# A change to a kernel

A Trainium2 kernel in raw Bass. Each change is traced through the code before it is run; then its result is given, and at the end why.

## The inputs

From the reference program:

~~~python
kernel_name = 'mk_flamingo_gated_d1_seqx_r8_8afc83'
~~~

The reference program's inputs, by name, type and shape:

~~~text
x: float32 [32, 56, 128]
ctx_1024: float32 [32, 1500, 128]
g_xattn: float32 [1]
g_ffn: float32 [1]
L0_xattn_Wq: float32 [128, 128]
L0_xattn_bq: float32 [128]
L0_xattn_Wk: float32 [128, 128]
L0_xattn_bk: float32 [128]
L0_xattn_Wv: float32 [128, 128]
L0_xattn_bv: float32 [128]
L0_xattn_Wo: float32 [128, 128]
L0_xattn_bo: float32 [128]
L0_ffn_router_w: float32 [160, 128]
L0_ffn_expert_bias: float32 [160]
L0_ffn_w_gate: float32 [160, 64, 128]
L0_ffn_w_down: float32 [160, 128, 64]
L0_ffn_w_gate_shared: float32 [64, 128]
L0_ffn_w_down_shared: float32 [128, 64]
~~~

## The kernel

This version passes the check below. Parts that the changes do not touch are left out, as marked.

~~~python
import concourse.bass as bass
from concourse import mybir
from contextlib import ExitStack
def flamingo_gated_block(nc, x, ctx, g_xattn, g_ffn, Wq, bq, Wk, bk, Wv, bv, Wo, bo,
                         router_w, expert_bias, w_gate, w_down, w_gate_shared, w_down_shared, out):
    fp32 = mybir.dt.float32
    fp16 = mybir.dt.float16
    ALU = mybir.AluOpType
    ACT = mybir.ActivationFunctionType
    AX = mybir.AxisListType
    B, T, D = x.shape
    C = ctx.shape[1]
    H = 16
    d = D // H
    E, I, _ = w_gate.shape
    TOP_K = 8
    ROUTED_SCALE = 2.5
    EPS_LN = 1e-5
    EPS_TOPK = 1e-9
    QSCALE = float(d) ** -0.5
    N = B * T
    PT = 2 * T
    NP = B // 2
    HT = H * T
    KT = 12
    KP = C // KT
    NCH = 3
    CK = C // NCH
    TPC = KT // NCH
    MT = HT // 128
    HG = 4
    GC = HT // HG
    VG = 8
    VC = 3 * T
    VW = 3 * d + 1
    OC = 4 * T
    PR = 4
    NTC = 4
    TC = N // NTC
    PPC = NP // NTC
    EP = E // 2
    WPP = EP // (B // 2)
    WR = 4
    LAG = 3
    PREP = {0: (0, 1, 2), 1: (3, 4)}
    SPREAD_AT, OUT_AT, NEG_AT = 5, 9, KT - 1
# ... lines 47 to 54 stand in the diff
    PROB_AT, TOP_AT, COMB_AT = (B + 1, 3), (B + 1, 4), (B + 1, 8)
    COMBT_AT = {(B + 1, 11): 0, (B + 2, 0): 1, (B + 2, 1): 2}
    stk = ExitStack()
    with stk:
        def sb(name, shape, dt=fp32):
            return stk.enter_context(nc.sbuf_tensor(name, shape, dt))
        def sem(name):
            return stk.enter_context(nc.semaphore(name))
# ... lines 63 to 66 left out
        den_spread = sb("den_spread", [128, 128])
        ones_d = sb("ones_d", [D, PT])
        w_raw = sb("w_raw", [128, 4, D])
        wqT = sb("wqT", [D, D])
        woT = sb("woT", [D, D])
        wk_hi = sb("wk_hi", [D, D], fp16)
        wk_lo = sb("wk_lo", [D, D], fp16)
# ... lines 74 to 76 left out
        bqc = sb("bqc", [D, 1])
        bqs = sb("bqs", [D, 1])
        bkc = sb("bkc", [D, 1])
        bvc = sb("bvc", [D, 1])
# ... lines 81 to 85 left out
        xt = sb("xt", [PT, NP, D])
        xc = sb("xc", [PT, NP, D])
        stat = sb("stat", [PT, 5, NP])
        xnT = sb("xnT", [D, N])
        q_hi = sb("q_hi", [D, N], fp16)
        q_lo = sb("q_lo", [D, N], fp16)
        q_stk = sb("q_stk", [128, HG, N], fp16)
        ctx_in = sb("ctx_in", [128, 2, KT, D])
        ctx_parts = sb("ctx_parts", [128, NCH, 2, TPC, D], fp16)
        ctT = sb("ctT", [D, 2, NCH, 2, TPC, 128], fp16)
        kparts = sb("kparts", [D, 2, 2, C], fp16)
        k_stk = sb("k_stk", [128, 2, HG, C], fp16)
        v_sb = sb("v_sb", [128, 2, KT, VG, 32])
# ... lines 99 to 117 left out
        c_scratch = nc.dram_tensor("c_scratch", [EP, 2, N], fp32, kind="Internal").ap()
        w_scratch = nc.dram_tensor("w_scratch", [EP, 128, 4, 128], fp16, kind="Internal").ap()
        def flat(ap, pattern, dt=None):
            a = ap.rearrange(pattern)
            return a.bitcast(dt) if dt is not None else a
        k_words = flat(kparts[:, :, :, :], "p a b c -> p (a b c)", fp32)
# ... lines 124 to 130 stand in the diff
        prob = k_words[0:PT, 0:NP * E].rearrange("p (n e) -> p n e", e=E)
        c_words = flat(ctx_in[:, :, :, :], "p a b c -> p (a b c)")
        comb = c_words[0:PT, 0:NP * E].rearrange("p (n e) -> p n e", e=E)
# ... lines 134 to 142 left out
        s_act = t_words[:, 2 * N:2 * N + 4 * TC].bitcast(fp32).rearrange("p (a t) -> p a t", a=2)
        bank = [stk.enter_context(nc.psum_tensor(f"bank{i}", [128, 512], fp32)) for i in range(8)]
        ST = [bank[0], bank[1]]
        SM = [bank[2], bank[3], bank[7]]
# ... lines 147 to 152 stand in the diff
        TOKB = [KB, KB, KB, bank[2]]
# ... lines 154 to 160 stand in the diff
            nrm_done op_done x2_done w_hi_done w_lo_done
            xf_cp xh_cp xl_cp lg_mm lg_biased prob_done top_done comb_done cb_tr cb_cp c_stored
# ... lines 163 to 169 stand in the diff
         nrm_done, op_done, x2_done, w_hi_done, w_lo_done,
         xf_cp, xh_cp, xl_cp, lg_mm, lg_biased, prob_done, top_done, comb_done, cb_tr, cb_cp, c_stored,
         z_done, s_done, h_done, hh_done, hl_done, dn_done, y_cp, y_tr, fin_done, stored, dve_chain) = \
            [S[name] for name in names]
        ctx_here = [sem(f"ctx_here{i}") for i in range(2)]
        first_here = [sem(f"first_here{i}") for i in range(NCH)]
        pad_here = sem("pad_here")
        t_here = [sem(f"t_here{i}") for i in range(NCH)]
        kst_here = [sem(f"kst_here{i}") for i in range(2)]
        row_here = [sem(f"row_here{i}") for i in range(2)]
        w_here = [sem(f"w_here{i}") for i in range(WPP)]
        w_stored = [sem(f"w_stored{i}") for i in range(WPP)]
        c_here = [sem(f"c_here{i}") for i in range(WR)]
        ring_here = [sem(f"ring_here{i}") for i in range(WR)]
# ... lines 184 to 190 stand in the diff
        def num(hu):
            return hu[0] * 2 + hu[1]
        def on(step, n):
            return not isinstance(step[0], int) or 0 <= num(step) - n < B
# ... lines 195 to 202 stand in the diff
            if 4 in before:
                before[4]()
            with eng.Fori(2, loop_to // 2) as h:
                body((h, 0))
                body((h, 1))
            for s in range(loop_to, B + 3):
                body((s // 2, s % 2))
        def aside(step, k, *stages):
            for at, stage in stages:
                if isinstance(step[0], int) and (num(step), k) == at:
                    stage()
        def chunks_at(k, place):
            i = 2 * k + place
            return [i] if i < MT * NCH else []
        def tile_at(step, k, late):
            j = k - LAG - late
# ... lines 219 to 250 stand in the diff
                for n, g in enumerate((g_xattn, g_ffn)):
                    sp.dma_start(g_raw[:, n:n + 1], row(g).to_broadcast([PT, 1])).then_inc(small_in, 16)
                sp.dma_start(sh_raw[0:I, 0, :], w_gate_shared).then_inc(late_in, 16)
                sp.dma_start(sh_raw[:, 1, 0:I], w_down_shared).then_inc(late_in, 16)
# ... lines 255 to 263 stand in the diff
                          .then_inc(here, 16)
            def transpose_ctx(u, c, split, used):
                sp.wait_ge(pad_here, 32)
                sp.wait_ge(split_lo, split)
                if used is not None:
                    sp.wait_ge(vp_done, used)
                sp.dma_start_transpose(ctT[:, u, c, :, :, :].rearrange("p s j c -> p (s j) c"),
# ... lines 271 to 298 stand in the diff
                    h, u = back(step, 1)
                    b = num((h, u))
                    read, made = (b - 1) * (2 * KT), b * NCH + NCH
                    if not isinstance(h, int):
                        read, made = sp.to_reg(read), sp.to_reg(made)
                    until(sp, st_done, read)
                    sp.wait_ge(k_lo_done, made)
# ... lines 306 to 318 left out
                if isinstance(step[0], int) and num(step) in REST_ROWS_AT:
                    stack_queries(1, NTC, REST_ROWS_AT[num(step)], q_rest_rows)
                if on(step, 1):
                    u = back(step, 1)[1]
                    b = num(back(step, 1))
                    sp.wait_ge(qst_made, b + 1)
# ... lines 325 to 331 stand in the diff
                sp.dma_start_transpose(w_ring[:, n, :, :], w_scratch[n].rearrange("p b c -> p (b c)")).then_inc(ring_here[n], 16)
            def weights_of(n, q, t0=0, t1=N):
                for a in range(2):
                    src = c_scratch[n:n + 1, a, t0:t1] if isinstance(n, int) else \
# ... lines 336 to 364 left out
        def _(pool):
            made = [0]
            def const(ins):
                made[0] += 1
                ins.then_inc(consts, 1)
                pool.wait_ge(consts, made[0])
            const(pool.memset(ident[:, :], 0.0))
            const(pool.affine_select(out=ident[:, :], in_=ident[:, :], compare_op=ALU.not_equal, fill=1.0,
                                     base=0, pattern=[[-1, 128]], channel_multiplier=1))
            assert made[0] == IDENT
            def load_pair(h, i):
                for a in range(2):
                    pool.dma_start(w_in[a::2, i, 0, :], gate_pairs[bass.ds(h * WPP + i, 1), a].rearrange("a p c -> p (a c)"))\
                        .then_inc(w_here[i], 16)
                pool.dma_start(w_in[:, i, 1, :].rearrange("p (e c) -> p e c", e=2),
                               down_pairs[bass.ds(h * WPP + i, 1)].rearrange("a h e c -> h (a e) c"))\
                    .then_inc(w_here[i], 16)
            const(pool.memset(head_mask[:, :], 1.0))
            const(pool.affine_select(out=head_mask[:, :], in_=head_mask[:, :], compare_op=ALU.is_ge, fill=0.0,
                                     base=0, pattern=[[-d, H]], channel_multiplier=1))
            const(pool.affine_select(out=head_mask[:, :], in_=head_mask[:, :], compare_op=ALU.is_ge, fill=0.0,
                                     base=d - 1, pattern=[[d, H]], channel_multiplier=-1))
# ... lines 387 to 411 stand in the diff
                    split = pool.to_reg(split)
                pool.tensor_copy(ctx_parts[:, c, 0, :, :], ctx_in[:, u, j, :]).then_inc(split_hi, 1)
                pool.wait_ge(split_hi, split)
                pool.tensor_tensor(ctx_parts[:, c, 1, :, :], ctx_in[:, u, j, :], ctx_parts[:, c, 0, :, :],
                                   ALU.subtract).then_inc(split_lo, 1)
            def expert_pairs(step, pairs):
                h, u = step
                for i in pairs:
                    pool.wait_ge(w_here[i], h * 48 + 48)
                    if not isinstance(h, int) or h > 0:
                        pool.wait_ge(w_stored[i], h * 16)
                    split = h * WPP + (i + 1)
                    if not isinstance(split, int):
                        split = pool.to_reg(split)
                    down = w_in[:, i, 1, :].rearrange("p (e m) -> p e m", e=2)
                    hi, lo = (w_out[:, i, n, :].rearrange("p (m e) -> p e m", e=2) for n in (2, 3))
                    pool.tensor_copy(w_out[:, i, 0, :], w_in[:, i, 0, :])
                    pool.tensor_copy(hi, down).then_inc(w_hi_done, 1)
                    pool.wait_ge(w_hi_done, split)
                    pool.tensor_tensor(w_out[:, i, 1, :], w_in[:, i, 0, :], w_out[:, i, 0, :], ALU.subtract)
                    pool.tensor_tensor(lo, down, hi, ALU.subtract).then_inc(w_lo_done, 1)
                    pool.wait_ge(w_lo_done, h * WPP + (i + 1))
                    pool.dma_start(w_scratch[bass.ds(h * WPP + i, 1)].rearrange("a p b c -> p (a b) c"), w_out[:, i, :, :])\
                        .then_inc(w_stored[i], 16)
                    if not isinstance(h, int) or h + 1 < B // 2:
                        load_pair(h + 1, i)
            def first_rows():
                pool.wait_ge(q_rows, QROWS)
            def all_rows():
                pool.wait_ge(q_hi_done, NTC)
                pool.wait_ge(q_rest_rows, QROWS)
            def add_constant():
                pool.wait_ge(constant_made, 1)
                pool.wait_ge(ln_sub, 2)
                pool.tensor_tensor(xt[:, :, :], xt[:, :, :], bo_b[:, :].unsqueeze(1).to_broadcast([PT, NP, D]),
                                   ALU.add).then_inc(pre_done, 1)
# ... lines 448 to 455 stand in the diff
                    h, u = step
                    b = num(step)
                    until(pool, sm_done, (b - 1) * (MT * NCH))
                    pool.tensor_tensor(q_blk[:, u, :, :],
# ... lines 460 to 479 stand in the diff
                    until(pool, st_done, (b - 1) * (2 * KT))
                    for g in range(HG):
                        last = pool.tensor_tensor(q_st[0:96, u, g, :, :],
# ... lines 483 to 489 stand in the diff
                act.wait_ge(ln_sub, n)
                act.activation(sq, xc[:, p0:p1, :], ACT.Square).then_inc(ln_sq, 1)
            def load_root_table(n, sq, some):
                act.activation(sq[:, 0, 0:1], some, ACT.Sqrt).then_inc(table_loaded, 1)
                act.wait_ge(table_loaded, 1 if n == 1 else 2)
            def root(n, p0, p1):
                act.wait_ge(ln_var, n)
                act.activation(stat[:, 3, p0:p1], stat[:, 2, p0:p1], ACT.Sqrt).then_inc(ln_root, 1)
# ... lines 498 to 521 stand in the diff
                act.wait_ge(cv_mm, 1)
                act.wait_ge(sh_tr, 3)
# ... lines 524 to 530 stand in the diff
                    for f in range(2):
                        if there:
                            b = num(bt)
                            act.wait_ge(st_done, b * (2 * KT) + (2 * j + f + 1))
# ... lines 535 to 539 left out
                            evacuate(step, k - 1)
                    if k == 0 and on(step, 2):
# ... lines 542 to 550 stand in the diff
                          *((at, lambda c=c: weights_out(c)) for at, c in COMBT_AT.items()))
            def tokens(c):
                act.wait_ge(xn_tr, NTC + c + 1)
                if c == 0:
                    act.wait_ge(qblk_made, B)
                act.activation(q_hi[:, c * TC:(c + 1) * TC], TOKB[c][:, 0:TC], ACT.Copy).then_inc(xh_cp, 1)
            def sigmoid(n, p0, p1):
                act.wait_ge(lg_biased, (p1 + 2) // 3)
# ... lines 559 to 578 left out
            def evacuate(step, k):
# ... lines 580 to 586 left out
                if k >= 0 and on(step, 0):
# ... lines 588 to 590 left out
                    if k % TPC == 2:
                        act.wait_ge(kp_done, b * NCH + (c + 1))
                        if c == 0:
                            until(act, sm_done, (b - 1) * (MT * NCH))
                            if not isinstance(h, int) or h > 0:
# ... lines 596 to 602 stand in the diff
            tokens(NTC - 1)
            sigmoid(2, *LATE)
            for t in range(NTC):
                act.wait_ge(z_done, t + 1)
                act.activation(h_f[0:I, t, :], ZB[t][0:I, 0:TC], ACT.Silu).then_inc(s_done, 1)
                act.wait_ge(s_done, t + 1)
                act.activation(h_hi[0:I, t, :], h_f[0:I, t, :], ACT.Copy).then_inc(hh_done, 1)
# ... lines 610 to 638 left out
        def _(dve):
            v = nc.vector
            chained = [0]
            def link(ins):
                chained[0] += 1
                ins.then_inc(dve_chain, 1)
                dve.wait_ge(dve_chain, chained[0])
            v.memset(wo_m[:, :, :], 0.0).then_inc(o_cleared, 1)
            v.memset(ones_d[:, :], 1.0).then_inc(o_cleared, 1)
            def centre(p0, p1):
                link(v.reduce_sum(stat[:, 0, p0:p1], xt[:, p0:p1, :], axis=AX.X))
                link(v.tensor_scalar(stat[:, 1, p0:p1], stat[:, 0, p0:p1], -1.0 / D, None, ALU.mult))
                v.tensor_tensor(xc[:, p0:p1, :], xt[:, p0:p1, :],
                                stat[:, 1, p0:p1].unsqueeze(2).to_broadcast([PT, p1 - p0, D]),
                                ALU.add).then_inc(ln_sub, 1)
            def variance(n, sq, p0, p1):
                dve.wait_ge(ln_sq, n)
                link(v.reduce_sum(stat[:, 0, p0:p1], sq, axis=AX.X))
                v.tensor_scalar(stat[:, 2, p0:p1], stat[:, 0, p0:p1], 1.0 / D, EPS_LN, ALU.mult, ALU.add)\
                    .then_inc(ln_var, 1)
            def scale(n, p0, p1):
                dve.wait_ge(ln_root, n)
                link(v.reciprocal(stat[:, 4, p0:p1], stat[:, 3, p0:p1]))
                v.tensor_tensor(xc[:, p0:p1, :], xc[:, p0:p1, :],
                                stat[:, 4, p0:p1].unsqueeze(2).to_broadcast([PT, p1 - p0, D]),
                                ALU.mult).then_inc(ln_done, 1)
# ... lines 665 to 675 stand in the diff
            for n, (lo, hi) in enumerate(((wk_lo, wk_hi), (wv_lo, wv_hi))):
# ... lines 677 to 690 stand in the diff
                dve.wait_ge(sh_cp, 3)
                link(v.tensor_tensor(bo_b[:, :], SH[0:PT, I + D + E:I + 2 * D + E], bo_b[:, :], ALU.add))
                dve.wait_ge(gates_made, 1)
                v.tensor_scalar(bo_b[:, :], bo_b[:, :], tg[:, 0:1], None, ALU.mult).then_inc(constant_made, 1)
                v.tensor_tensor(sg[:, 1, :], SH[:, 0:I], sg[:, 0, :], ALU.subtract).then_inc(sh_lo, 1)
# ... lines 696 to 704 left out
            def body(step):
                for k in range(KT):
# ... lines 707 to 711 left out
                    if on(step, 3) and k == LAG:
                        b = num(back(step, 3))
                        dve.wait_ge(pv_done, b * KT + KT)
# ... lines 715 to 718 left out
                    if on(step, 1) and k == NEG_AT - 1:
                        b = num(back(step, 1))
                        dve.wait_ge(sm_maxed, b * (MT * NCH) + MT * NCH)
# ... lines 722 to 729 stand in the diff
                          *((at, lambda c=c: tokens(c)) for at, c in TOKENS_AT.items()),
                          *((at, lambda g=g: biased(g)) for at, g in LOGITS_AT.items()),
# ... lines 732 to 786 left out
            def normalise(step):
# ... lines 788 to 791 left out
                v.reciprocal(rec[:, :], VB[:, 0:OC]).then_inc(rec_done, 1)
                dve.wait_ge(rec_done, b + 1)
                if u == 0:
# ... lines 795 to 801 stand in the diff
            scale(4, *LATE)
# ... lines 803 to 806 left out
            for t in range(NTC):
                dve.wait_ge(hh_done, t + 1)
                v.tensor_tensor(h_lo[0:I, t, :], h_f[0:I, t, :], h_hi[0:I, t, :], ALU.subtract).then_inc(hl_done, 1)
# ... lines 810 to 849 left out
        def _(pe):
            pe.wait_ge(consts, IDENT)
            pe.wait_ge(weights_in, 16 * 4)
            for n in range(4):
                pe.transpose(bank[n][:, 0:D], w_raw[:, n, :], ident[:, :]).then_inc(wp_tr, 1)
            def transpose_tokens(c, bank_c):
                for i in range(PPC):
                    last = pe.transpose(bank_c[:, i * PT:(i + 1) * PT], xc[:, c * PPC + i, :], ident[0:PT, 0:PT])
                last.then_inc(xn_tr, 1)
            pe.wait_ge(wp_cp, 4)
            pe.wait_ge(wp_lo, 2)
# ... lines 861 to 874 stand in the diff
                pe.transpose(SH[0:I, I:I + D], sh_raw[:, 1, 0:I], ident[:, :]).then_inc(sh_tr, 1)
                for a in range(2):
                    last = pe.transpose(SH[:, I + D + a * (E // 2):I + D + (a + 1) * (E // 2)], r_raw[:, a, :],
                                        ident[0:E // 2, 0:E // 2])
                last.then_inc(sh_tr, 1)
# ... lines 880 to 890 stand in the diff
                pe.wait_ge(constant_made, 1)
                pe.wait_ge(ob_cleared, 1)
            def rows_here():
                pe.wait_ge(wo_rows, 16 * H)
            def value_product(bt, j):
                h, u = bt
                b = num(bt)
                pe.wait_ge(exp_done, b * (2 * KT) + (2 * j + 2))
                if j % TPC == 0:
                    pe.wait_ge(v_copied, b * NCH + (j // TPC + 1))
                if j == 0:
                    until(pe, o_copied, b)
                for g in range(VG):
                    at, w = (0, VC) if g < 4 else (VC, T)
                    src = VC * g if g < 4 else 4 * VC + T * (g - 4)
                    last = pe.matmul(OB[32 * (g % 4):32 * (g % 4) + VW, at:at + w],
# ... lines 907 to 909 left out
            def scores(bt, j, f):
# ... lines 911 to 916 left out
                for g in (2 * f, 2 * f + 1):
                    last = pe.matmul(ST[f][0:KP, (g % 2) * GC:(g % 2 + 1) * GC],
                                     k_stk[0:97, u, g, j * KP:(j + 1) * KP],
                                     q_st[0:97, u, g, :, :].rearrange("p a t -> p (a t)"), start=True, stop=True)
                last.then_inc(st_done, 1)
            def maxima(step, i):
                u = back(step, 1)[1]
                b = num(back(step, 1))
                m, c = i // NCH, i % NCH
                if i == 0:
# ... lines 927 to 932 stand in the diff
                pe.matmul(SM[i % NSM][:, 0:CK], rows, kparts[:, u, 0, c * CK:(c + 1) * CK],
                          start=True, stop=True).then_inc(sm_done, 1)
            def body(step):
                for k in range(KT):
# ... lines 937 to 957 left out
                    if on(step, 1) and k % TPC == 3:
# ... lines 959 to 965 left out
                        for i in range(TPC):
                            for n, (part, w) in enumerate(((0, wv_hi), (0, wv_lo), (1, wv_hi))):
                                last = pe.matmul(VB[0:KP, i * D:(i + 1) * D], ctT[:, u, c, part, i, 0:KP],
                                                 w[:, :], start=(n == 0), stop=(n == 2))
                        last.then_inc(vp_done, 1)
                    if on(step, 3) and k == SPREAD_AT:
                        b = num(back(step, 3))
                        if on(step, 1):
                            pe.wait_ge(v_copied, num(back(step, 1)) * NCH + 1)
                        else:
                            pe.wait_ge(v_copied, B * NCH)
                            pe.wait_ge(x2_done, b // 2)
                        pe.wait_ge(o_copied, b + 1)
                        pe.matmul(VB[:, 0:OC], den_spread[:, :], o_raw[:, :], start=True, stop=True).then_inc(spread_done, 1)
                    if on(step, 3) and k == OUT_AT and back(step, 3)[1] == 1:
                        h = back(step, 3)[0]
                        if on(step, 1):
                            pe.wait_ge(v_copied, num(back(step, 1)) * NCH + 2)
                        pe.wait_ge(nrm_done, h * 2 + 2)
                        for n in range(4):
                            last = pe.matmul(VB[0:PT, 0:D], o_nrm[:, n, :, :].rearrange("p a t -> p (a t)"),
                                             wo_m[:, n, :], start=(n == 0), stop=(n == 3))
                        last.then_inc(op_done, 1)
                    if on(step, 1) and k == NEG_AT:
# ... lines 990 to 997 stand in the diff
            def tokens(c):
                if c == 0:
                    pe.wait_ge(ln_done, 3)
                    pe.wait_ge(k_lo_done, B * NCH)
                elif c < 3:
                    pe.wait_ge(xl_cp, c)
                else:
                    pe.wait_ge(ln_done, 4)
# ... lines 1006 to 1023 left out
            def weights_out(c):
# ... lines 1025 to 1031 left out
                for a in range(2):
                    for i in range(PPC):
                        last = pe.transpose(CTB[2 * c + a][0:EP, i * PT:(i + 1) * PT],
# ... lines 1035 to 1041 stand in the diff
            def shared_up(t):
                for i, (a, b) in enumerate(hilo):
                    last = pe.matmul(ZB[t][0:I, 0:TC], sg[:, a, :], xparts[b][:, t * TC:(t + 1) * TC],
                                     start=(i == 0), stop=(i == 2))
                last.then_inc(z_done, 1)
            def up(m, t, q):
                pe.wait_ge(s_done, m - (NTC - 1))
                for j, (a, b) in enumerate(hilo):
                    last = pe.matmul(ZB[t][:, 0:TC], w_ring[:, q, a, :], xparts[b][:, t * TC:(t + 1) * TC],
# ... lines 1051 to 1124 left out
~~~

## The check

Each version is built for the chip and then run in the instruction-level simulator with its race detector on. The run must end, and the outputs must be finite and agree with the reference within bounds. A version can fail by a data race, a semaphore race, a deadlock, NaN or inf, wrong values, a read of memory that it has not written, or a refusal by the build. The simulator fills memory that was never written with NaN and refuses most reads of bytes that still belong to an earlier tile.

## Change 1, to the kernel above

~~~diff
--- before.py
+++ after.py
@@ -47,8 +47,12 @@
     NSM = 3
     EARLY, LATE = (0, 12), (12, NP)
     FIRST, REST = (0, PPC), (PPC, NP)
-    CENTRE_REST_AT, VAR_REST_AT, SCALE_REST_AT, TOKENS_REST_AT, Q_REST_AT = (0, 3), (0, 4), (0, 5), (0, 7), (0, 9)
-    CONSTANT_AT, BANK_FREE_AT, ROWS_AT = (1, 11), (2, 1), (3, 11)
+    VAR_REST_AT, RSTD_REST_AT, SCALE_REST_AT = (1, 1), (1, 2), (1, 3)
+    TOKENS_REST_AT = {(1, 5): (1, 3), (1, 8): (3, 4)}
+    Q_REST_AT = {(1, 6): (1, 3), (1, 9): (3, 4)}
+    Q_HI_REST_AT = {(1, 7): (1, 3), (1, 10): (3, 4)}
+    Q_LO_REST_AT = {(1, 8): (1, 3), (1, 11): (3, 4)}
+    SHARED_AT, GATES_AT, CONSTANT_AT, QUERIES_FREE_AT, OUT_FREE_AT = (1, 11), (2, 0), (2, 3), (2, 1), (3, 1)
     CENTRE_AT, VAR_AT, SCALE_AT = (B, 0), (B, 2), (B, 3)
     TOKENS_AT = {(B, 5): 0, (B, 9): 1, (B + 1, 0): 2}
     LOGITS_AT = {(B + 1, 1): (0, 1), (B + 1, 2): (2, 3)}
@@ -124,7 +128,6 @@
         e_words = flat(p_exp[:, :, :], "p a b -> p (a b)")
         sq_rest = e_words[0:PT, 0:(NP - PPC) * D].rearrange("p (n c) -> p n c", c=D)
         sq_first = e_words[0:PT, (NP - PPC) * D:NP * D].rearrange("p (n c) -> p n c", c=D)
-        q_tmp = e_words[:, NP * D:NP * D + TC]
         sq_early = xnT[0:PT, 0:EARLY[1] * D].rearrange("p (n c) -> p n c", c=D)
         sq_late = flat(w_in[0:PT, :, :, :], "p a b c -> p (a b c)")[:, 0:(NP - LATE[0]) * D]\
             .rearrange("p (n c) -> p n c", c=D)
@@ -147,6 +150,7 @@
         OB = bank[4]
         KB = bank[5]
         VB = bank[6]
+        FKB = [KB, SM[2], SM[1]]
         SH = bank[4]
         YB = [bank[0], bank[1], bank[2], bank[3]]
         ZB = [bank[4], bank[5], bank[6], bank[7]]
@@ -154,7 +158,7 @@
         LGB = [bank[2], bank[3], bank[7], bank[5], bank[3], bank[0]]
         CTB = [bank[2], bank[3], bank[7], bank[5], bank[2], bank[3], bank[1], bank[2]]
         names = """consts weights_in bias_in small_in late_in x_in x_rest wp_tr wp_cp wp_lo
-            ln_sub ln_sq ln_var ln_root table_loaded ln_done xn_tr xn_cp bqs_made gates_made bv_made
+            ln_sub ln_sq ln_var ln_root rstd_made table_loaded ln_done xn_tr xn_cp bqs_made gates_made bv_made
             q_mm q_hi_done q_lo_done q_rows q_rest_rows k_ones ob_cleared wo_rows cv_mm constant_made pre_done sh_tr sh_cp sh_lo o_cleared
             split_hi split_lo kp_done k_hi_done k_lo_done vp_done v_copied qblk_made qst_made
             sm_done sm_maxed neg_made neg_tr neg_copied st_done exp_done pv_done o_copied rec_done spread_done
@@ -163,7 +167,7 @@
             z_done s_done h_done hh_done hl_done dn_done y_cp y_tr fin_done stored dve_chain""".split()
         S = {name: sem(name) for name in names}
         (consts, weights_in, bias_in, small_in, late_in, x_in, x_rest, wp_tr, wp_cp, wp_lo,
-         ln_sub, ln_sq, ln_var, ln_root, table_loaded, ln_done, xn_tr, xn_cp, bqs_made, gates_made, bv_made,
+         ln_sub, ln_sq, ln_var, ln_root, rstd_made, table_loaded, ln_done, xn_tr, xn_cp, bqs_made, gates_made, bv_made,
          q_mm, q_hi_done, q_lo_done, q_rows, q_rest_rows, k_ones, ob_cleared, wo_rows, cv_mm, constant_made, pre_done, sh_tr, sh_cp, sh_lo, o_cleared,
          split_hi, split_lo, kp_done, k_hi_done, k_lo_done, vp_done, v_copied, qblk_made, qst_made,
          sm_done, sm_maxed, neg_made, neg_tr, neg_copied, st_done, exp_done, pv_done, o_copied, rec_done, spread_done,
@@ -184,7 +188,9 @@
         IDENT, MASKS, K_ONES, V_ONES = 2, 11, 12, 14
         NSMALL = 4
         QROWS = 16 * 3 * HG
-        REST_ROWS_AT = {1: (0,), 2: (1,), 3: (2,)}
+        REST_ROWS_AT = {2: (0, 1), 3: (2,)}
+        QB = [bank[0], bank[0], bank[1], bank[0]]
+        CTX = 32
         def back(hu, n):
             v = hu[1] - n
             return (hu[0] + v // 2, v % 2)
@@ -195,8 +201,8 @@
         def until(eng, s, value):
             if not isinstance(value, int) or value > 0:
                 eng.wait_ge(s, value)
-        def attention(eng, body, loop_to=B, before={}):
-            for s in range(4):
+        def attention(eng, body, loop_to=B, before={}, first=0):
+            for s in range(first, 4):
                 if s in before:
                     before[s]()
                 body((s // 2, s % 2))
@@ -219,32 +225,27 @@
             return (j, back(step, 2), on(step, 2)) if j >= 0 else (j + KT, back(step, 3), on(step, 3))
         def row(ap):
             return ap.rearrange("(a n) -> a n", a=1)
+        def load_rows(eng, here, dst, src):
+            for p0, p1 in ((0, 112), (112, KP)):
+                eng.dma_start(dst[p0:p1], src[p0:p1]).then_inc(here, 16)
+        def load_x(eng, p0, p1, here):
+            for b in range(2):
+                eng.dma_start(xt[b * T:(b + 1) * T, p0:p1, :],
+                              x.rearrange("(n b) t c -> b t n c", b=2)[b, :, p0:p1, :]).then_inc(here, 16)
         gate_pairs = w_gate.rearrange("(n e) i h -> n e i h", e=2)
         down_pairs = w_down.rearrange("(n e) h i -> n h e i", e=2)
         block = stk.enter_context(nc.Block())
         @block.sync
         def _(sp):
-            def load_x(p0, p1, here):
-                for b in range(2):
-                    sp.dma_start(xt[b * T:(b + 1) * T, p0:p1, :],
-                                 x.rearrange("(n b) t c -> b t n c", b=2)[b, :, p0:p1, :]).then_inc(here, 16)
             def load_chunk(c):
                 j = slice(c * TPC, (c + 1) * TPC)
-                sp.dma_start(ctx_in[0:KP, 0, j, :], ctx[0].rearrange("(p j) c -> p j c", j=KT)[:, j, :])\
-                  .then_inc(first_here[c], 16)
-            load_x(*FIRST, x_in)
+                load_rows(sp, first_here[c], ctx_in[0:KP, 0, j, :], ctx[0].rearrange("(p j) c -> p j c", j=KT)[:, j, :])
+            load_x(sp, *FIRST, x_in)
+            load_chunk(0)
             for n, w in enumerate((Wq, Wk, Wv, Wo)):
                 sp.dma_start(w_raw[:, n, :], w).then_inc(weights_in, 16)
-            load_chunk(0)
-            for u in range(2):
-                sp.dma_start(ctx_in[KP:128, u, :, :], ctx[0].rearrange("(p j) c -> p j c", j=KT)[0:128 - KP, :, :])\
-                  .then_inc(pad_here, 16)
-            for dst, src in ((bqc, bq), (bkc, bk), (bvc, bv)):
-                sp.dma_start(dst[:, :], src.rearrange("(p a) -> p a", a=1)).then_inc(bias_in, 16)
             for c in range(1, NCH):
                 load_chunk(c)
-            load_x(*REST, x_rest)
-            sp.dma_start(ctx_in[0:KP, 1, :, :], ctx[1].rearrange("(p j) c -> p j c", j=KT)).then_inc(ctx_here[1], 16)
             def small_inputs():
                 sp.dma_start(bo_b[:, :], row(bo).to_broadcast([PT, D])).then_inc(small_in, 16)
                 sp.dma_start(eb_b[:, :], row(expert_bias).to_broadcast([PT, E])).then_inc(small_in, 16)
@@ -255,9 +256,10 @@
                 sp.dma_start(r_raw[:, :, :], router_w.rearrange("(a p) h -> p a h", a=2)).then_inc(late_in, 16)
             def stack_queries(c0, c1, parts, here):
                 sp.wait_ge(q_hi_done, c1)
-                sp.wait_ge(q_lo_done, c1)
                 cols = slice(c0 * TC, c1 * TC)
                 for r in parts:
+                    if r == 1:
+                        sp.wait_ge(q_lo_done, c1)
                     part = (q_hi, q_lo, q_hi)[r]
                     for g in range(HG):
                         sp.dma_start(q_stk[32 * r:32 * r + 32, g, cols], part[32 * g:32 * g + 32, cols])\
@@ -271,28 +273,29 @@
                                        ctx_parts[:, c, :, :, :].rearrange("p s j c -> p (s j c)")).then_inc(t_here[c], 16)
             for c in range(NCH):
                 transpose_ctx(0, c, c + 1, None)
-            stack_queries(0, 1, (0, 1, 2), q_rows)
             small_inputs()
             def ones_rows():
                 sp.wait_ge(consts, K_ONES)
                 for u, g0 in ((0, 1), (1, 0)):
                     sp.dma_start(k_stk[96:97, u, g0:HG, :],
                                  k_stk[96:97, 0, 0:1, :].to_broadcast([1, HG - g0, C])).then_inc(k_ones, 16)
-            def output_rows():
+            def first_queries():
+                stack_queries(0, 1, (0, 2, 1), q_rows)
+                ones_rows()
+            def output_rows(h0, h1):
                 sp.wait_ge(wp_cp, 4)
                 sp.wait_ge(o_cleared, 1)
-                for h in range(H):
+                for h in range(h0, h1):
                     g, c = (h // 3, h % 3) if h < 12 else (h - 12, 3)
                     p0 = 32 * g + (d * c if c < 3 else 0)
                     sp.dma_start(wo_m[p0:p0 + d, c, :], woT[d * h:d * h + d, :]).then_inc(wo_rows, 16)
-            ones_rows()
             def load_ctx(step):
                 if on(step, -2):
                     h, u = back(step, -2)
                     b = num((h, u))
                     sp.wait_ge(split_lo, (b - 1) * NCH)
-                    sp.dma_start(ctx_in[0:KP, u, :, :], ctx[bass.ds(b, 1)].rearrange("a (p j) c -> p (a j) c", j=KT))\
-                      .then_inc(ctx_here[u], 16)
+                    load_rows(sp, ctx_here[u], ctx_in[0:KP, u, :, :],
+                              ctx[bass.ds(b, 1)].rearrange("a (p j) c -> p (a j) c", j=KT))
             def body(step):
                 load_ctx(step)
                 if on(step, 1):
@@ -325,7 +328,8 @@
                     sp.wait_ge(neg_copied, b + 1)
                     sp.dma_start(q_st[96:97, u, :, :, :].rearrange("p a b c -> p (a b c)"), neg_row[:, :])\
                       .then_inc(row_here[u], 16)
-            attention(sp, body, B - 2, {2: output_rows})
+            attention(sp, body, B - 2, {1: first_queries, 3: lambda: output_rows(0, H // 2),
+                                        4: lambda: output_rows(H // 2, H)})
             for i in range(WPP):
                 sp.wait_ge(w_stored[i], 16 * (B // 2))
             for n in range(WR):
@@ -387,25 +391,14 @@
             const(pool.tensor_copy(ident16[:, :], ident[:, :]))
             for r in range(3):
                 const(pool.tensor_copy(stack_mask[32 * r:32 * r + 32, :], head_mask[32 * r:32 * r + 32, 4 * r:4 * r + 4]))
-            const(pool.memset(den_spread[:, :], 0.0))
-            const(pool.affine_select(out=den_spread[:, :].rearrange("p (g n) -> p g n", g=4),
-                                     in_=den_spread[:, :].rearrange("p (g n) -> p g n", g=4),
-                                     compare_op=ALU.not_equal, fill=1.0,
-                                     base=3 * d, pattern=[[32, 4], [0, 32]], channel_multiplier=-1))
-            assert made[0] == MASKS
-            const(pool.memset(k_stk[96:97, 0, 0, :], 1.0))
-            assert made[0] == K_ONES
-            const(pool.memset(v_sb[:, :, :, 0:4, 3 * d:VW], 1.0))
-            const(pool.memset(v_sb[:, :, :, 4:VG, d:VW], 1.0))
-            assert made[0] == V_ONES
             def split_ctx(bt, c):
                 h, u = bt
                 b = num(bt)
                 j = slice(c * TPC, (c + 1) * TPC)
                 if isinstance(h, int) and b == 0:
-                    pool.wait_ge(first_here[c], 16)
+                    pool.wait_ge(first_here[c], CTX)
                 elif c == 0:
-                    pool.wait_ge(ctx_here[u], h * 16 + (16 if u else 0))
+                    pool.wait_ge(ctx_here[u], h * CTX + (CTX if u else 0))
                 until(pool, t_here[c], b * 16)
                 split = b * NCH + (c + 1)
                 if not isinstance(split, int):
@@ -448,8 +441,17 @@
             pool.wait_ge(pad_here, 32)
             for c in range(NCH):
                 split_ctx((0, 0), c)
-            for i in range(WPP):
-                load_pair(0, i)
+            const(pool.memset(den_spread[:, :], 0.0))
+            const(pool.affine_select(out=den_spread[:, :].rearrange("p (g n) -> p g n", g=4),
+                                     in_=den_spread[:, :].rearrange("p (g n) -> p g n", g=4),
+                                     compare_op=ALU.not_equal, fill=1.0,
+                                     base=3 * d, pattern=[[32, 4], [0, 32]], channel_multiplier=-1))
+            assert made[0] == MASKS
+            const(pool.memset(k_stk[96:97, 0, 0, :], 1.0))
+            assert made[0] == K_ONES
+            const(pool.memset(v_sb[:, :, :, 0:4, 3 * d:VW], 1.0))
+            const(pool.memset(v_sb[:, :, :, 4:VG, d:VW], 1.0))
+            assert made[0] == V_ONES
             pool.wait_ge(q_hi_done, 1)
             def body(step):
                 if on(step, 0):
@@ -460,20 +462,13 @@
                                        q_hi[:, bass.ds(b * T, T)].unsqueeze(1).to_broadcast([D, H, T]),
                                        head_mask[:, :].unsqueeze(2).to_broadcast([D, H, T]), ALU.mult)\
                         .then_inc(qblk_made, 1)
+                for c in range(NCH):
+                    if on(step, -1):
+                        split_ctx(back(step, -1), c)
+                    if on(step, 2):
+                        expert_pairs(back(step, 2), PREP[step[1]][c:c + 1])
                 if isinstance(step[0], int) and num(step) == 1:
                     first_rows()
-                if on(step, -1):
-                    split_ctx(back(step, -1), 0)
-                if on(step, 0):
-                    expert_pairs(step, PREP[step[1]][0:1])
-                if on(step, -1):
-                    split_ctx(back(step, -1), 1)
-                if on(step, 0):
-                    expert_pairs(step, PREP[step[1]][1:2])
-                if on(step, -1):
-                    split_ctx(back(step, -1), 2)
-                if on(step, 0):
-                    expert_pairs(step, PREP[step[1]][2:])
                 if on(step, 1):
                     h, u = back(step, 1)
                     b = num((h, u))
@@ -483,7 +478,10 @@
                                                   q_stk[0:96, g, bass.ds(b * T, T)].unsqueeze(1).to_broadcast([96, HG, T]),
                                                   stack_mask[:, :].unsqueeze(2).to_broadcast([96, HG, T]), ALU.mult)
                     last.then_inc(qst_made, 1)
-            attention(pool, body, B - 2, {3: add_constant, 4: all_rows})
+            def first_pairs():
+                for i in range(WPP):
+                    load_pair(0, i)
+            attention(pool, body, B - 2, {2: first_pairs, 3: add_constant, 4: all_rows})
         @block.scalar
         def _(act):
             def square(n, sq, p0, p1):
@@ -498,24 +496,50 @@
             def query_tokens(c0, c1):
                 for c in range(c0, c1):
                     act.wait_ge(xn_tr, c + 1)
-                    act.activation(xnT[:, c * TC:(c + 1) * TC], bank[c][:, 0:TC], ACT.Copy).then_inc(xn_cp, 1)
+                    act.activation(xnT[:, c * TC:(c + 1) * TC], QB[c][:, 0:TC], ACT.Copy).then_inc(xn_cp, 1)
             def queries(c0, c1):
                 for c in range(c0, c1):
                     act.wait_ge(q_mm, c + 1)
-                    act.activation(q_hi[:, c * TC:(c + 1) * TC], bank[c][:, 0:TC],
-                                   ACT.Identity, bias=bqs[:, 0:1], scale=QSCALE).then_inc(q_hi_done, 1)
+                    act.activation(q_hi[:, c * TC:(c + 1) * TC], QB[c][:, 0:TC],
+                                   ACT.Identity, bias=bqs[:, 0:1]).then_inc(q_hi_done, 1)
+            def first_keys(c):
+                act.wait_ge(kp_done, c + 1)
+                act.activation(kparts[:, 0, 0, c * CK:(c + 1) * CK], FKB[c][:, 0:CK],
+                               ACT.Identity, bias=bkc[:, 0:1]).then_inc(k_hi_done, 1)
+            def square_rest():
+                act.wait_ge(ln_sub, 2)
+                for p in range(*REST):
+                    last = act.activation(sq_rest[:, p - PPC, :], xc[:, p, :], ACT.Square, accum_out=stat[:, 0, p:p + 1])
+                last.then_inc(ln_sq, 1)
+            def scale_rest():
+                act.wait_ge(rstd_made, 1)
+                for p in range(*REST):
+                    last = act.activation(xc[:, p, :], xc[:, p, :], ACT.Copy, scale=stat[:, 4, p:p + 1])
+                last.then_inc(ln_done, 1)
+            for u in range(2):
+                act.dma_start(ctx_in[KP:128, u, :, :], ctx[0].rearrange("(p j) c -> p j c", j=KT)[0:128 - KP, :, :])\
+                   .then_inc(pad_here, 16)
+            for dst, src in ((bqc, bq), (bkc, bk), (bvc, bv)):
+                act.dma_start(dst[:, :], src.rearrange("(p a) -> p a", a=1)).then_inc(bias_in, 16)
+            load_x(act, *REST, x_rest)
+            load_rows(act, ctx_here[1], ctx_in[0:KP, 1, :, :], ctx[1].rearrange("(p j) c -> p j c", j=KT))
             act.wait_ge(o_cleared, 2)
             load_root_table(1, sq_first, ones_d[0:PT, 0:1])
             square(1, sq_first, *FIRST)
             for n, w in enumerate((wqT, wk_hi, wv_hi, woT)):
                 act.wait_ge(wp_tr, n + 1)
-                act.activation(w[:, :], bank[n][:, 0:D], ACT.Copy).then_inc(wp_cp, 1)
+                act.activation(w[:, :], bank[n][:, 0:D], ACT.Copy, scale=QSCALE if n == 0 else 1.0).then_inc(wp_cp, 1)
             root(1, *FIRST)
             act.wait_ge(bias_in, 16 * 3)
             act.activation(bqs[:, :], bqc[:, :], ACT.Copy, scale=QSCALE).then_inc(bqs_made, 1)
             query_tokens(0, 1)
+            first_keys(0)
             act.wait_ge(bqs_made, 1)
             queries(0, 1)
+            first_keys(1)
+            first_keys(2)
+            square_rest()
+            act.wait_ge(consts, V_ONES)
             def gates_and_shared():
                 act.wait_ge(small_in, 16 * NSMALL)
                 act.activation(tg[:, :], g_raw[:, :], ACT.Tanh).then_inc(gates_made, 1)
@@ -524,7 +548,6 @@
                 act.activation(sg[:, 0, :], SH[:, 0:I], ACT.Copy).then_inc(sh_cp, 1)
                 act.activation(sd[:, 0, :], SH[0:I, I:I + D], ACT.Copy).then_inc(sh_cp, 1)
                 act.activation(rT[:, :], SH[:, I + D:I + D + E], ACT.Copy).then_inc(sh_cp, 1)
-                act.wait_ge(consts, V_ONES)
             def body(step):
                 for k in range(KT):
                     j, bt, there = tile_at(step, k, 0)
@@ -542,9 +565,10 @@
                         values(back(step, 2), NCH - 1)
                     elif k and k % TPC == 0 and on(step, 1):
                         values(back(step, 1), (k - 1) // TPC)
-                    aside(step, k, (VAR_REST_AT, lambda: square(2, sq_rest, *REST)),
-                          (SCALE_REST_AT, lambda: root(2, *REST)), (TOKENS_REST_AT, lambda: query_tokens(1, NTC)),
-                          (Q_REST_AT, lambda: queries(1, NTC)),
+                    aside(step, k, (VAR_REST_AT, lambda: root(2, *REST)), (SCALE_REST_AT, scale_rest),
+                          *((at, lambda c=c: query_tokens(*c)) for at, c in TOKENS_REST_AT.items()),
+                          *((at, lambda c=c: queries(*c)) for at, c in Q_HI_REST_AT.items()),
+                          (GATES_AT, gates_and_shared),
                           (VAR_AT, lambda: square(3, sq_early, *EARLY)), (SCALE_AT, lambda: root(3, *EARLY)),
                           *((at, lambda c=c: tokens(c)) for at, c in TOKENS_AT.items()),
                           (PROB_AT, lambda: sigmoid(1, *EARLY)),
@@ -596,7 +620,7 @@
                                 act.wait_ge(kst_here[u], h * (16 * 3 * HG))
                         act.activation(kparts[:, u, 0, c * CK:(c + 1) * CK], KB[:, 0:CK],
                                        ACT.Identity, bias=bkc[:, 0:1]).then_inc(k_hi_done, 1)
-            attention(act, body, B, {1: gates_and_shared})
+            attention(act, body, B, first=1)
             load_root_table(4, sq_late, stat[:, 2, 0:1])
             square(4, sq_late, *LATE)
             root(4, *LATE)
@@ -665,11 +689,14 @@
             def queries(c0, c1):
                 for c in range(c0, c1):
                     dve.wait_ge(q_hi_done, c + 1)
-                    if c:
-                        dve.wait_ge(q_lo_done, c)
-                    link(v.tensor_scalar(q_tmp, bank[c][:, 0:TC], QSCALE, bqs[:, 0:1], ALU.mult, ALU.add))
-                    v.tensor_tensor(q_lo[:, c * TC:(c + 1) * TC], q_tmp, q_hi[:, c * TC:(c + 1) * TC],
-                                    ALU.subtract).then_inc(q_lo_done, 1)
+                    v.scalar_tensor_tensor(out=q_lo[:, c * TC:(c + 1) * TC], in0=QB[c][:, 0:TC], scalar=bqs[:, 0:1],
+                                           in1=q_hi[:, c * TC:(c + 1) * TC],
+                                           op0=ALU.add, op1=ALU.subtract).then_inc(q_lo_done, 1)
+            def first_keys(c):
+                dve.wait_ge(k_hi_done, c + 1)
+                v.scalar_tensor_tensor(out=kparts[:, 0, 1, c * CK:(c + 1) * CK], in0=FKB[c][:, 0:CK], scalar=bkc[:, 0:1],
+                                       in1=kparts[:, 0, 0, c * CK:(c + 1) * CK],
+                                       op0=ALU.add, op1=ALU.subtract).then_inc(k_lo_done, 1)
             dve.wait_ge(x_in, 32)
             centre(*FIRST)
             variance(1, sq_first, *FIRST)
@@ -677,14 +704,22 @@
                 dve.wait_ge(wp_cp, n + 2)
                 v.tensor_tensor(lo[:, :], bank[n + 1][:, 0:D], hi[:, :], ALU.subtract).then_inc(wp_lo, 1)
             scale(1, *FIRST)
+            dve.wait_ge(x_rest, 32)
+            centre(*REST)
             dve.wait_ge(bias_in, 16 * 3)
             dve.wait_ge(bqs_made, 1)
             queries(0, 1)
+            for c in range(NCH):
+                first_keys(c)
             dve.wait_ge(o_cleared, 2)
             v.tensor_scalar(bv_rep[:, :], ones_d[:, :], bvc[:, 0:1], None, ALU.mult).then_inc(bv_made, 1)
-            def centre_rest():
-                dve.wait_ge(x_rest, 32)
-                centre(*REST)
+            def variance_rest():
+                dve.wait_ge(ln_sq, 2)
+                v.tensor_scalar(stat[:, 2, REST[0]:REST[1]], stat[:, 0, REST[0]:REST[1]], 1.0 / D, EPS_LN,
+                                ALU.mult, ALU.add).then_inc(ln_var, 1)
+            def rstd_rest():
+                dve.wait_ge(ln_root, 2)
+                v.reciprocal(stat[:, 4, REST[0]:REST[1]], stat[:, 3, REST[0]:REST[1]]).then_inc(rstd_made, 1)
             def constant_term():
                 dve.wait_ge(small_in, 16 * NSMALL)
                 dve.wait_ge(cv_mm, 1)
@@ -722,8 +757,8 @@
                         until(dve, neg_tr, b)
                         v.tensor_reduce(neg_max[:, :], part_max[:, :, :], axis=AX.X, op=ALU.max,
                                         negate=True).then_inc(neg_made, 1)
-                    aside(step, k, (CENTRE_REST_AT, centre_rest), (VAR_REST_AT, lambda: variance(2, sq_rest, *REST)),
-                          (SCALE_REST_AT, lambda: scale(2, *REST)), (Q_REST_AT, lambda: queries(1, NTC)),
+                    aside(step, k, (VAR_REST_AT, variance_rest), (RSTD_REST_AT, rstd_rest),
+                          *((at, lambda c=c: queries(*c)) for at, c in Q_LO_REST_AT.items()),
                           (CONSTANT_AT, constant_term),
                           (CENTRE_AT, lambda: centre(*EARLY)), (VAR_AT, lambda: variance(3, sq_early, *EARLY)),
                           (SCALE_AT, lambda: scale(3, *EARLY)),
@@ -795,7 +830,7 @@
                     until(dve, op_done, h)
                 v.tensor_tensor(o_nrm[:, :, u, :], rec[:, :].rearrange("p (n t) -> p n t", t=T),
                                 o_raw[:, :].rearrange("p (n t) -> p n t", t=T), ALU.mult).then_inc(nrm_done, 1)
-            attention(dve, body)
+            attention(dve, body, first=1)
             dve.wait_ge(x2_done, NP)
             centre(*LATE)
             variance(4, sq_late, *LATE)
@@ -861,14 +896,24 @@
             def query_tokens(n, c0, c1):
                 pe.wait_ge(ln_done, n)
                 for c in range(c0, c1):
-                    transpose_tokens(c, bank[c])
+                    if c:
+                        pe.wait_ge(q_lo_done, 2 if c == 3 else 1)
+                    transpose_tokens(c, QB[c])
             def queries(c0, c1):
                 for c in range(c0, c1):
                     pe.wait_ge(xn_cp, c + 1)
-                    pe.matmul(bank[c][:, 0:TC], wqT[:, :], xnT[:, c * TC:(c + 1) * TC], start=True, stop=True)\
+                    pe.matmul(QB[c][:, 0:TC], wqT[:, :], xnT[:, c * TC:(c + 1) * TC], start=True, stop=True)\
                       .then_inc(q_mm, 1)
+            def first_keys(c):
+                pe.wait_ge(t_here[c], 16)
+                for i, (w, part) in enumerate(((wk_hi, 0), (wk_lo, 0), (wk_hi, 1))):
+                    last = pe.matmul(FKB[c][:, 0:CK], w[:, :], ctT[:, 0, c, part, :, 0:KP], start=(i == 0), stop=(i == 2))
+                last.then_inc(kp_done, 1)
             query_tokens(1, 0, 1)
+            first_keys(0)
             queries(0, 1)
+            first_keys(1)
+            first_keys(2)
             def shared_and_router():
                 pe.wait_ge(late_in, 16 * 3)
                 pe.transpose(SH[:, 0:I], sh_raw[0:I, 0, :], ident[0:I, 0:I]).then_inc(sh_tr, 1)
@@ -880,11 +925,11 @@
                 pe.wait_ge(bv_made, 1)
                 pe.matmul(SH[0:PT, I + D + E:I + 2 * D + E], bv_rep[:, :], woT[:, :], start=True, stop=True)\
                   .then_inc(cv_mm, 1)
+            def queries_free():
                 pe.wait_ge(q_hi_done, NTC)
                 pe.wait_ge(q_lo_done, NTC)
-                pe.wait_ge(consts, MASKS)
-            def bank_free():
                 pe.wait_ge(k_ones, 32)
+            def out_free():
                 pe.wait_ge(consts, V_ONES)
                 pe.wait_ge(sh_cp, 3)
                 pe.wait_ge(sh_lo, 1)
@@ -927,6 +972,8 @@
                     pe.wait_ge(qblk_made, b + 1)
                     pe.wait_ge(k_hi_done, b * NCH + NCH)
                 until(pe, sm_maxed, b * (MT * NCH) + (i - (NSM - 1)))
+                if i == 0 and not on(step, 2):
+                    pe.wait_ge(k_lo_done, NCH)
                 if i == NSM - 1:
                     until(pe, neg_copied, b)
                 rows = q_blk[:, u, :, :].rearrange("p a t -> p (a t)")[:, 128 * m:128 * m + 128]
@@ -990,8 +1037,9 @@
                         b = num(back(step, 1))
                         pe.wait_ge(neg_made, b + 1)
                         pe.transpose(SM[NSM - 1][0:MT, 0:64].bitcast(fp16), neg_max[:, :], ident16[:, :]).then_inc(neg_tr, 1)
-                    aside(step, k, (TOKENS_REST_AT, lambda: query_tokens(2, 1, NTC)),
-                          (Q_REST_AT, lambda: queries(1, NTC)), (BANK_FREE_AT, bank_free), (ROWS_AT, rows_here),
+                    aside(step, k, *((at, lambda c=c: query_tokens(2, *c)) for at, c in TOKENS_REST_AT.items()),
+                          *((at, lambda c=c: queries(*c)) for at, c in Q_REST_AT.items()),
+                          (SHARED_AT, shared_and_router), (QUERIES_FREE_AT, queries_free), (OUT_FREE_AT, out_free),
                           *((at, lambda c=c: tokens(c)) for at, c in TOKENS_AT.items()),
                           *((at, lambda g=g: logits(g)) for at, g in LOGITS_AT.items()),
                           *((at, lambda c=c: weights_out(c)) for at, c in COMBT_AT.items()))
@@ -1035,7 +1083,7 @@
                                             comb[:, c * PPC + i, :].rearrange("p (m a) -> p a m", a=2)[:, a, :],
                                             ident[0:PT, 0:PT])
                     last.then_inc(cb_tr, 1)
-            attention(pe, body, B, {1: shared_and_router})
+            attention(pe, body, B, {4: rows_here}, 1)
             hilo = ((0, 0), (1, 0), (0, 1))
             xparts = (q_hi, q_lo)
             hparts = (h_hi, h_lo)
~~~

### Trace

1. The diff, in order.
- Schedule constants: the rest-LN and query places move to step 1. SHARED_AT (1,11), GATES_AT (2,0), CONSTANT_AT (2,3), QUERIES_FREE_AT (2,1) and OUT_FREE_AT (3,1) replace CONSTANT_AT (1,11), BANK_FREE_AT (2,1) and ROWS_AT (3,11).
- q_tmp goes; FKB = banks 5, 7, 3; semaphore rstd_made is added; QB = banks 0, 0, 1, 0; CTX = 32; REST_ROWS_AT changes; `attention` gains `first`.
- SP: loads are split in two DMAs, some move to ACT, and query stacking, ones rows and wo rows move later.
- Pool: den_spread and ones constants follow the first splits; expert pairs go from step s to s+2.
- ACT: QSCALE is folded into wqT; first_keys, square_rest and scale_rest are new; gates_and_shared moves to (2,0).
- DVE: fused q_lo, first_keys, variance_rest and rstd_rest.
- PE: first_keys, QB waits, bank_free split into queries_free and out_free, and a k_lo_done wait in maxima.
- ACT, DVE and PE start at step 1.

2. Context loads. Each of the two DMAs adds 16, and Pool waits `first_here[c], CTX` = 32. For ctx_here, b=1 waits 32, b=2 waits 1*32, and b=3 waits 64. The b=3 load is issued after split_lo ≥ 6, so Pool has already passed 32 for b=1. Only the full count is used, so partial completions cannot satisfy a wait.

3. Pool constants. The count is 2 for ident, 3 for head_mask, 1 for ident16 and 3 for stack_mask, which makes 9. den_spread brings it to 11, k ones to 12 and v ones to 14, so the asserts hold. ACT waits V_ONES before its body writes v_sb.

4. First keys. FKB[2] is bank 3, which held the Wo transpose; PE has `pe.wait_ge(wp_cp, 4)` before it. Bank 7 is fresh. DVE reads after k_hi_done, so ACT and DVE do not read one bank at once. The maxima of b=0 reuse banks 2, 3 and 7, and `if i == 0 and not on(step, 2): pe.wait_ge(k_lo_done, NCH)` fires in step 1. That reuse is ordered.

5. Rest layer norm. centre(*REST) gives ln_sub 2, and its read of stat[:,0] is linked before that. ACT then writes stat[:,0] through accum_out; DVE waits ln_sq 2, ACT waits ln_var 2, DVE waits ln_root 2, ACT waits rstd_made. ACT's ln_done increment to 2 follows PE's wait for 1, through xn_tr 1. The ScalarE affine step takes a [P,1] pointer scale, so the scale form is legal by the Trainium skill's "ScalarE: Activation LUTs".

6. Queries. Could bank 0 be overwritten early? c=1 waits q_lo_done 1 and c=3 waits q_lo_done 2, which covers c=1's last read. Bank 1 for c=2 was freed by wp_lo. Scores use banks 0 and 1 from (2,3), and queries_free at (2,1) waits for 4 and 4. q = (x·Wq)·QSCALE + bq·QSCALE still holds, and the fused op has one PSUM tensor input.

7. Expert pairs. Step 2 gives h=0, a loop trip gives h-1, and steps 32 and 33 give h=15. first_pairs runs before step 2. PREP slices 0:1, 1:2 and 2:3 cover (0,1,2) and (3,4). Does ACT's sq_late in w_in collide with the later pair work? EARLY and WPP imply NP = 16, so sq_late is 512 words; the slices imply 256 words a pair, so it covers pairs 0 and 1. They are handled in step 32 before that step's `qst_made` increment, which ACT's last scores depend on. No collision there.

8. Bank 4 is both OB and SH. PE writes SH in shared_and_router at (1,11). ACT reads it at (2,0). DVE reads it in constant_term at (2,3): `v.tensor_tensor(bo_b..., SH[0:PT, ...])` and `v.tensor_tensor(sg[:, 1, :], SH[:, 0:I], ...)` with sh_lo. PE's protection is out_free: V_ONES, sh_cp 3, sh_lo 1, constant_made 1, ob_cleared 1. It now runs at (3,1). When does the first value_product write OB?

9. tile_at gives j = k - 3 - late on back(step,2), so b=0's j=0 falls at k = 3+late of step 2, and j=11 at k = 2+late of step 3. PE's call for value products is left out, but `late` is bounded. PE at k == SPREAD_AT = 5 of step 3 waits `o_copied, b + 1` for the same b, and DVE waits `pv_done, b * KT + KT` at k == LAG = 3. All twelve products must be issued by then, so late is at most 3, and DVE's place points to 1 or 2. The first product is therefore in step 2, around k=4 or 5 and at most k=6, long before (3,1).

10. Does another wait order it after DVE's (2,3) work? value_product waits exp_done, v_copied, and `until(pe, o_copied, b)`, which is empty for b=0. exp_done and v_copied come from ACT. ACT passed gates_and_shared at (2,0), so sh_cp is covered in effect. ACT has no printed wait on sh_lo, constant_made or ob_cleared here.

11. The remaining path is maxima's `sm_maxed` wait. In step 2, b=1, chunk i waits for 24 + i - 2. At k=4, i is 8 and 9, needing 30 and 31, so DVE chunks through index 6. Those belong to DVE's k=3 or earlier, and its aside comes after the k=3 reductions as printed. Only i=11 at k=5 needs index 8, from DVE's k=4. A product at k=4 is unordered with constant_term, and one at k=5 is too if it precedes i=11. late=3 would order it, but DVE stopped at k=3 of a later step would then need PE past i=11, which itself needs DVE's k=4 chunks: a cycle, unless PE places products before maxima.

12. Overlap in bytes: products write columns 0 to 4T on partitions 32(g%4) onward, and DVE reads SH[:, 0:I] on all partitions, so the same words are involved. The OB clearing that ob_cleared reports has its line left out; if it lands after j=0 it would also erase results. By the Trainium skill's "PSUM — Partial Sum Buffer", a TensorE write against a VectorE access in one bank and quadrant is a collision even at other columns.

13. Other places. out_free before the spread at (3,5) still covers den_spread. rows_here before step 4 precedes the first output projection at (4,9), and SP issues wo rows by its own step 4. k_ones is waited at (2,1), before scores. SP's step 2 stacking waits on step 1 products, so no cycle is seen.

14. Weighing: banks, counts and expert timing close. The out_free guard sits about nine places after the first OB write, while DVE's SH reads moved to (2,3). The forecast is a data race on bank 4 between PE's first value products and DVE's constant_term. Wrong values would be a consequence behind it. The doubt left is the unseen `late` argument and the order inside PE's body.

Verdict before the run: it fails with a data race (chance of passing: 14 in 100).

### Result

The version failed with a data race.

~~~text
PsumBankConflict: PSUM bank conflict (core 0): PE WRITE(bank4) and the earlier DVE READ(bank4) both use PSUM bank 4, partitions 0-31, and nothing orders them: the earlier instruction is DVE instruction #62 and engine PE is only synchronized with DVE instructions through #57.
Prior Instruction I-2465 : DVE TensorTensor out=[dt.float16@sd_set+128:[[256, 64], [1, 128]]] in=[dt.float32@bank4_set+64:[[512, 64], [1, 128]], dt.float16@sd_set:[[256, 64], [1, 128]]] op=AluOpType.subtract  update:S[dve_chain]++1
Current Instruction I-3545 :  PE Matmult wait:S[v_copied]>=1 out=[dt.float32@bank4_set:[[512, 25], [1, 168]]] in=[dt.float32@p_exp_set:[[3584, 125], [1, 168]], dt.float32@v_sb_set:[[6144, 125], [1, 25]]] start_tensor_calc=True stop_tensor_calc=False tile_size=(128, 32) tile_position=(0, 0) 
~~~

## Trying a fix

Steps 8 to 11 found this. DVE instruction #62, reading bank4 into `sd`, belongs to `constant_term` at (2,3); PE's first product is ordered only through #57, because `out_free` waits at (3,1). That guard must run on PE between `constant_term` and the first product.

~~~diff
--- before.py
+++ after.py
@@ -53,5 +53,5 @@
     Q_HI_REST_AT = {(1, 7): (1, 3), (1, 10): (3, 4)}
     Q_LO_REST_AT = {(1, 8): (1, 3), (1, 11): (3, 4)}
-    SHARED_AT, GATES_AT, CONSTANT_AT, QUERIES_FREE_AT, OUT_FREE_AT = (1, 11), (2, 0), (2, 3), (2, 1), (3, 1)
+    SHARED_AT, GATES_AT, CONSTANT_AT, QUERIES_FREE_AT, OUT_FREE_AT = (1, 11), (2, 0), (2, 3), (2, 1), (2, 3)
     CENTRE_AT, VAR_AT, SCALE_AT = (B, 0), (B, 2), (B, 3)
     TOKENS_AT = {(B, 5): 0, (B, 9): 1, (B + 1, 0): 2}
~~~

PE's `aside` closes its k=3 body, so the waits for `sh_lo`, `constant_made` and `ob_cleared` precede any products at k=4 or later. DVE at (2,3) should need maxima chunks through 7 and ACT's (2,0) work, already released by then. The risks are a first product inside k=3, a left-out DVE wait that closes a cycle, or a second race hidden by this one. The place of #57 favours a product at k=4 or later. Chance of passing: 86 in 100.

The patched version deadlocked.

~~~text
DeadlockException: Deadlock detected!
simulate(): machine quiescent with 6 timeline(s) still parked — deadlock:
  Core 0: ACT waits for PE, PE waits for SP, SP waits for ACT.
  The program has branches, so an instruction said to be still to come may never run.
  Core 0: ACT is stuck at I-5972 (FusedRegOps, just before kernel.py:560): st_done (Sem151) is 42 and must be >= 43. PE I-4025 (Matmult, kernel.py:963) would add 1, but comes 4 instructions after I-4009, where PE is stuck; 101 more instructions would add to it.
  Core 0: PE is stuck at I-4009 (RegisterMove, just before kernel.py:963): wo_rows (Sem129) is 128 and must be >= 256. SP I-230 (DMACopy, kernel.py:291) would add 16, but comes 2 instructions after I-227, where SP is stuck; 7 more instructions would add to it.
[cut]
~~~

### A second try, on top of the first

The first try's fault is gone: the run passed bank 4's first products, and a deadlock it hid now shows. PE stops in `rows_here` before step 4, with `wo_rows` at 128 of 256. SP issues the other eight rows only before its own step 4, hence after `neg_copied` for b=2 in step 3; that is likely the ACT event SP awaits. ACT needs `st_done` 43 = 24 + 2*9 + 1, so b=1, j=9, f=0, which `tile_at` puts at step 4, k=0. PE issues those scores after `rows_here`, closing the cycle. SP's place 4 for `output_rows(H // 2, H)` set it off. All rows must be issued before SP's step 3. Moving both halves one step earlier keeps the split; PE's `aside` cannot place a wait inside looped step 4.

~~~diff
--- before.py
+++ after.py
@@ -329,6 +329,6 @@
                     sp.dma_start(q_st[96:97, u, :, :, :].rearrange("p a b c -> p (a b c)"), neg_row[:, :])\
                       .then_inc(row_here[u], 16)
-            attention(sp, body, B - 2, {1: first_queries, 3: lambda: output_rows(0, H // 2),
-                                        4: lambda: output_rows(H // 2, H)})
+            attention(sp, body, B - 2, {1: first_queries, 2: lambda: output_rows(0, H // 2),
+                                        3: lambda: output_rows(H // 2, H)})
             for i in range(WPP):
                 sp.wait_ge(w_stored[i], 16 * (B // 2))
~~~

Before its step 3, SP needs only work up to step 2's negated maxima, likely copied by ACT at step 3, k=0, which PE reaches without `rows_here`. The rows wait on `wp_cp` and `o_cleared`, both early, and sixteen rows still sum to 256. Step 3's SP wait can then be met once PE enters step 4. The remaining risk is a later race or a wrong value that the deadlock hid. Chance of passing: 82 in 100.

The patched version passed the check.

The run confirms that both waits can be met and that the check finds no further fault; the patched version was not run on a chip. It cures both faults. It gives up part of the later issue of the rows: the first half goes out before SP's step 2 again, as before the change, and the second half one step later. Moving the first half too was not shown to be needed. "All rows must be issued before SP's step 3" is false: PE's wait could instead stand at `OUT_AT` in step 4. ACT's `neg_copied` and the product's place were guesses at left-out lines, and the printed part of the message names no wait at which SP stood.

## Why change 1 failed

Two TensorE and VectorE accesses to one PSUM bank and quadrant need an order between them. The message applies that rule, and the Trainium skill's "PSUM — Partial Sum Buffer" gives it. Before the change, `CONSTANT_AT` at (1, 11) and the waits of `bank_free` at (2, 1) protected bank 4 ahead of step 2's products. A chip would be harmed where the two accesses meet: the skill records collision errors and wrong reads, and the columns overlap as well.

The second fault has another rule: a wait must not precede, on its own engine, work that the awaited increment depends on through other engines. Before the change, SP issued all sixteen rows before its step 2, and PE waited for them at (3, 11), so nothing SP needed for the rows lay beyond PE's wait. The change delayed both halves of the issue and put the second behind SP's step 3, without moving the wait behind the work that SP then depends on. This wait is needed only by the first output projection, at (4, 9).

The trace in hindsight. The forecast of a data race was right. Steps 8 to 10 decided it: one bank under two names, `out_free` at (3, 1), and a first product in step 2 with no wait on DVE's reads.

Step 13 missed the second fault. It placed SP's row issue by its own step 4 and saw no cycle, but it did not follow SP's step 3 back to PE's scores in step 4.

Step 11 is false in "waits for 24 + i - 2" and "needing 30 and 31". The first message's 168 columns are `VC = 3 * T`, so T = 56, MT = 896/128 = 7 and MT * NCH = 21; i = 8 and 9 need 27 and 28. The index 6 conclusion survives.

Steps 9 and 11 rested on the unseen `late` and body order, and step 12 on the left-out clearing. The first result settles that no `sm_maxed` wait orders the pair. The reported read is the `sd` subtraction rather than either line quoted in step 8. T = 56 also agrees with step 7's NP = 16: 20 would make TC 560, beyond a 512-word bank.

To carry over. When schedule constants move a wait-only guard for a PSUM bank reused under two names, compute the place of the new use's first write and check that the guard comes before it on the engine that writes, and that its waits cover the other engines' last reads. When an issue moves later, follow everything its queue waits for first, and check that none of it lies behind the wait for that issue.
